# A change to a kernel

A Trainium2 kernel in raw Bass. Each change is traced through the code before it is run; then its result is given, and at the end why.

## The inputs

From the reference program:

~~~python
kernel_name = 'mk_adj_ffn_d1_adj_r2_f8a32e'
_drawn_inputs = setup_inputs
def setup_inputs(seed: int=0):
    np.random.seed(seed)
    _w = jnp.asarray
    def _rec_inputs():
        import jax
        import jax.numpy as jnp
        _gk = jax.random.key(seed)
        x = -0.0005207 + 1.001 * jax.random.normal(jax.random.fold_in(_gk, 1), (2048, 128), jnp.float32)
        _a = jax.random.bernoulli(jax.random.fold_in(_gk, 2), 0.00390625, (2048, 2048))
        _a = jnp.logical_or(_a, jnp.swapaxes(_a, -1, -2))
        _a = jnp.logical_or(_a, jnp.eye(2048, dtype=bool))
        _af = _a.astype(jnp.float32)
        _af = _af * jax.random.uniform(jax.random.fold_in(_gk, 3), (2048, 2048), jnp.float32, 0.05, 1)
        adj = _af
        return (x, adj)
    x, adj = _rec_inputs()
    def _L0_gnn_setup():
        import jax, jax.numpy as jnp
        import numpy as np
        key = jax.random.key(seed)
        k1, k2, k3, k4 = jax.random.split(key, 4)
        N, F_in, F_out = (4096, 128, 128)
        x = jax.random.normal(k1, (N, F_in), dtype=jnp.float32)
        adj = jax.random.uniform(k2, (N, N), dtype=jnp.float32)
        lim = 1.0 / np.sqrt(F_in)
        W = jax.random.uniform(k3, (F_out, F_in), dtype=jnp.float32, minval=-lim, maxval=lim)
        b = jax.random.uniform(k4, (F_out,), dtype=jnp.float32, minval=-lim, maxval=lim)
        return {'x': x, 'adj': adj, 'W': W, 'b': b}
    _L0_gnn_all = _L0_gnn_setup()
    _L0_gnn_in = {k: v for k, v in _L0_gnn_all.items() if k in ('W', 'b')}
    del _L0_gnn_all
    def _L0_ffn_setup():
        import jax, jax.numpy as jnp
        import numpy as np
        D_MODEL = 128
        N_EXPERTS = 16
        HIDDEN = 256
        SCALE = 0.02
        key = jax.random.key(seed)
        ks = jax.random.split(key, 5)
        x = jax.random.normal(ks[0], (4, 4096, D_MODEL), dtype=jnp.float32)
        gate_w = jax.random.normal(ks[1], (D_MODEL, N_EXPERTS), dtype=jnp.float32) * SCALE
        gate_b = jnp.zeros((N_EXPERTS,), dtype=jnp.float32)
        w1 = jax.random.normal(ks[2], (N_EXPERTS, D_MODEL, HIDDEN), dtype=jnp.float32) * SCALE
        w2 = jax.random.normal(ks[3], (N_EXPERTS, D_MODEL, HIDDEN), dtype=jnp.float32) * SCALE
        w3 = jax.random.normal(ks[4], (N_EXPERTS, HIDDEN, D_MODEL), dtype=jnp.float32) * SCALE
        return {'x': x, 'gate_w': gate_w, 'gate_b': gate_b, 'w1': w1, 'w2': w2, 'w3': w3}
    _L0_ffn_all = _L0_ffn_setup()
    _L0_ffn_in = {k: v for k, v in _L0_ffn_all.items() if k in ('gate_w', 'gate_b', 'w1', 'w2', 'w3')}
    del _L0_ffn_all
    return {'x': x, 'adj': adj, 'L0_gnn_W': _L0_gnn_in['W'], 'L0_gnn_b': _L0_gnn_in['b'], 'L0_ffn_gate_w': _L0_ffn_in['gate_w'], 'L0_ffn_gate_b': _L0_ffn_in['gate_b'], 'L0_ffn_w1': _L0_ffn_in['w1'], 'L0_ffn_w2': _L0_ffn_in['w2'], 'L0_ffn_w3': _L0_ffn_in['w3']}
def setup_inputs(seed=0):
    import zlib
    import numpy as np
    out = dict(_drawn_inputs(seed))
    spreads = {'L0_ffn_gate_b': (0.0, 0.8)}
    factors = {'L0_ffn_gate_w': 8.0, 'L0_ffn_w1': 8.0, 'L0_ffn_w2': 8.0, 'L0_ffn_w3': 8.0}
    for name, (base, spread) in spreads.items():
        noise = np.random.default_rng([zlib.crc32(name.encode()), seed]).standard_normal(out[name].shape)
        drawn = base * np.exp(spread * noise) if base else spread * noise
        out[name] = jnp.asarray(drawn.astype(out[name].dtype))
    for name, factor in factors.items():
        out[name] = (out[name] * factor).astype(out[name].dtype)
    return out
~~~

## The kernel

This version passes the check below. Parts that the changes do not touch are left out, as marked.

~~~python
from contextlib import ExitStack
from itertools import count
import numpy as np
import concourse.bass as bass
from concourse import mybir
F32 = mybir.dt.float32
BF16 = mybir.dt.bfloat16
I32 = mybir.dt.int32
U32 = mybir.dt.uint32
ALU = mybir.AluOpType
ACT = mybir.ActivationFunctionType
AX_X = mybir.AxisListType.X
P = 128
BANK = 512
EPS = 1e-5
def graph_moe(nc, x, adj, w_gnn, b_gnn, gate_w, gate_b, w1, w2, w3, out):
    N, D = x.shape
    E, _, HID = w1.shape
    NT = N // P
    TOPK = 2
    RING = 4
    EAGER = BANK // P
    NPAIR = NT // 2
    XG = BANK // D
    NXG = NT // XG
    BLOCKS = BANK // P
    GROUPS = NT // BLOCKS
    HALF = N // 2
    HC = HID // P
    REGION = P + N
    NULL_ROW = E * REGION
    SLOTS = TOPK * N
    NTILE = SLOTS // P + E - 1
    ROW = D + 2
    NTP = NTILE + 1
    assert D == P and HC == 2 and 2 * HID == BANK and NT % RING == 0 and EAGER == RING
    with ExitStack() as ctx:
        def sb(name, shape, dtype=F32):
            return ctx.enter_context(nc.sbuf_tensor(name, shape, dtype))
        def sem(name):
            return ctx.enter_context(nc.semaphore(name))
        x_sorted = nc.dram_tensor("x_sorted", [NULL_ROW + P, ROW], F32, kind="Internal").ap()
        y_tokens = nc.dram_tensor("y_tokens", [SLOTS, D], F32, kind="Internal").ap()
        adjT = sb("adjT", [P, NT * N])
        a_rows = sb("a_rows", [P, RING, N])
        folded = sb("folded", [P, 2, HALF])
        x_mid = sb("x_mid", [P, NT, D])
        support = sb("support", [P, NT, D])
        scaled = sb("scaled", [P, NT, D])
# ... lines 50 to 57 left out
        before = sb("before", [P, P], BF16)
# ... lines 59 to 73 left out
        row_sum = sb("row_sum", [P, NT])
# ... lines 75 to 99 left out
        prior = sb("prior", [NTP, E])
# ... lines 101 to 110 left out
        WROW = BANK + HID
# ... lines 112 to 116 left out
        def over(shape, pattern=None, **sizes):
            nonlocal used
            n = int(np.prod(shape))
            part = late[:, used:used + n]
            used += n
            return part.rearrange(pattern, **sizes) if pattern else part
        acc_sb = over([2, 2, P], "p (c t n) -> p c t n", c=2, t=2)
        rows = over([2, 2, TOPK, ROW], "p (c t k n) -> p c t k n", c=2, t=2, k=TOPK)
# ... lines 125 to 132 left out
        bank = [ctx.enter_context(nc.psum_tensor(f"bank{i}", [P, BANK], F32)) for i in range(8)]
# ... lines 134 to 136 left out
        par_loaded = sem("par_loaded")
        a_loaded = [sem(f"a_loaded{i}") for i in range(RING)]
        x_stat = sem("x_stat")
        x_var_ready = sem("x_var_ready")
# ... lines 141 to 148 left out
        transposed = sem("transposed")
        copied = sem("copied")
        fold_done = sem("fold_done")
        row_step = sem("row_step")
        root_ready = sem("root_ready")
        scale_step = sem("scale_step")
        eager_done = sem("eager_done")
        acc_done = sem("acc_done")
        acc_copied = sem("acc_copied")
        back_psum = sem("back_psum")
        mix_step = sem("mix_step")
        var_ready = sem("var_ready")
        rstd_ready = sem("rstd_ready")
        rows_ready = sem("rows_ready")
        dest_ready = sem("dest_ready")
        rowsT_psum = sem("rowsT_psum")
        rowsT_ready = sem("rowsT_ready")
        logits_psum = sem("logits_psum")
        gap_ready = sem("gap_ready")
        e_ready = sem("e_ready")
        pick_step = sem("pick_step")
        member_ready = sem("member_ready")
        members_ready = sem("members_ready")
        rank_psum = sem("rank_psum")
        gate_step = sem("gate_step")
        slot_ready = sem("slot_ready")
        rows_sent = [sem(f"rows_sent{i}") for i in range(2)]
# ... lines 176 to 197 left out
        NCONST = 14
        serial = count()
        LAG = 3
        FULL = NTILE - LAG
        assert FULL % RING == 0
        def load_values(eng, first, n, most):
            regs = [eng.alloc_register(f"{eng.engine}_entry{i}_{next(serial)}") for i in range(n)]
            eng.load(regs, table[0:1, bass.ds(first, n)])
            return [eng.snap(reg, min_val=0, max_val=most) for reg in regs]
        def steps(eng, step, load_weight_columns=None):
            load = load_weight_columns or (lambda first, n: None)
            head = LAG + RING
            v = load(0, head - 1)
# ... lines 211 to 217 left out
            v = load(NTILE - LAG, LAG)
            for i in range(LAG):
                s = NTILE + i
                step(s, s % RING, s // RING, range(i + 1, LAG + 1), lambda n: v[i + LAG - n])
        block = ctx.enter_context(nc.Block())
        @block.sync
        def _(sp):
            x_v = x.rearrange("(i p) d -> p i d", p=P)
            for g in range(NXG):
                part = slice(g * XG, (g + 1) * XG)
                sp.dma_start(x_mid[:, part], x_v[:, part]).then_inc(x_loaded[g], 16)
            def load_rows(k, u):
                sp.dma_start(a_rows[:, u, :], adj[bass.ds(k * P, P), :]).then_inc(a_loaded[u], 16)
            for u in range(RING):
                load_rows(u, u)
            with sp.Fori(0, NT // RING - 1) as r:
                for u in range(RING):
                    sp.wait_ge(transposed, (RING * r + u + 1) * GROUPS)
                    sp.wait_ge(fold_done, RING * r + u + 1)
                    load_rows(RING * r + u + RING, u)
            sp.wait_ge(consts, NCONST)
            for e in range(E + 1):
                sp.dma_start(x_sorted[e * REGION:e * REGION + P, :], pad[:]).then_inc(pads_sent, 16)
            sp.wait_ge(eager_done, 1)
            sp.wait_ge(acc_done, 1)
            w_v = w_all.rearrange("p (e n) -> p e n", e=E)
            sp.dma_start(w_v[:, :, 0:HID], w1.rearrange("e d h -> d e h")).then_inc(w_loaded, 16)
            sp.dma_start(w_v[:, :, HID:BANK], w2.rearrange("e d h -> d e h")).then_inc(w_loaded, 16)
            for c in range(HC):
                sp.dma_start(w_v[:, :, BANK + c * D:BANK + (c + 1) * D],
                             w3[:, c * P:(c + 1) * P, :].rearrange("e h d -> h e d")).then_inc(w_loaded, 16)
            for i in range(2):
                sp.wait_ge(rows_sent[i], 16 * 2 * TOPK * NPAIR // 2)
            sp.wait_ge(pads_sent, 16 * (E + 1))
            sp.wait_ge(table_ready, 1)
            def load_tile(first, u):
                sp.dma_start(xg[:, u, :], x_sorted[bass.ds(first, P), :]).then_inc(xg_loaded[u], 16)
            first = load_values(sp, 0, RING, NULL_ROW)
            for t in range(RING):
                load_tile(first[t], t)
            rounds = NTILE // RING
            with sp.Fori(0, rounds - 1) as r:
                first = load_values(sp, RING * r + RING, RING, NULL_ROW)
                for u in range(RING):
                    sp.wait_ge(meta_ready, RING * r + u + 1)
                    load_tile(first[u], u)
            first = load_values(sp, RING * rounds, NTILE - RING * rounds, NULL_ROW)
            for t in range(RING * rounds, NTILE):
                sp.wait_ge(meta_ready, t - RING + 1)
                load_tile(first[t % RING], t % RING)
            for u in range(RING):
                sp.wait_ge(y_sent[u], 16 * len(range(u, NTILE, RING)))
            z_dram = y_tokens.rearrange("(i p k) d -> p i (k d)", p=P, k=TOPK)
            for q in range(RING):
                part = slice(q * NT // RING, (q + 1) * NT // RING)
                sp.dma_start(z_buf[:, part].rearrange("p i k d -> p i (k d)"), z_dram[:, part]).then_inc(z_loaded[q], 16)
            out_v = out.rearrange("(i p) d -> p i d", p=P)
            for q in range(RING):
                part = slice(q * NT // RING, (q + 1) * NT // RING)
                sp.wait_ge(out_ready, q + 1)
                sp.dma_start(out_v[:, part], x_mid[:, part]).then_inc(out_sent, 16)
            sp.wait_ge(out_sent, 16 * RING)
        @block.gpsimd
        def _(pool):
# ... lines 282 to 293 left out
            nc.gpsimd.memset(zeros_e[:], 0.0).then_inc(consts, 1)
            exact = dict(allow_small_or_imprecise_dtypes=True)
            nc.gpsimd.iota(iota_e[:], pattern=[[1, E]], base=0, channel_multiplier=0, **exact).then_inc(consts, 1)
            nc.gpsimd.iota(region_row[:], pattern=[[REGION, E]], base=P, channel_multiplier=0, **exact).then_inc(consts, 1)
# ... lines 298 to 301 left out
            nc.gpsimd.iota(pad[:, D + 1:ROW].bitcast(I32), pattern=[[0, 1]], base=SLOTS, channel_multiplier=0).then_inc(consts, 1)
            def x_root(g):
                pool.wait_ge(x_var_ready, g + 1)
                part = slice(g * XG, (g + 1) * XG)
                nc.gpsimd.tensor_tensor(x_rstd[:, part], x_var[:, part], minus_half[:, part],
                                        ALU.pow).then_inc(x_rstd_ready, 1)
            def fold(k, u, q, first=False):
                pool.wait_ge(a_loaded[u], 16 * (q + 1))
                if not first:
                    pool.wait_ge(row_step, 3 * (k - 1) - 2)
                nc.gpsimd.tensor_tensor(folded[:, u % 2, :], a_rows[:, u, 0:HALF], a_rows[:, u, HALF:N],
                                        ALU.add).then_inc(fold_done, 1)
            def take_root(k):
                pool.wait_ge(row_step, 3 * k + 3)
                nc.gpsimd.tensor_tensor(root[:, bass.ds(k, 1)], degree[:, bass.ds(k, 1)],
                                        minus_half[:, 0:1], ALU.pow).then_inc(root_ready, 1)
            pool.wait_ge(consts, 2)
            x_root(0)
            x_root(1)
            for k in range(RING):
                fold(k, k, 0, first=k < 2)
                if k == 0:
                    x_root(2)
                    x_root(3)
                else:
                    take_root(k - 1)
            with pool.Fori(0, NT // RING - 1) as r:
                for u in range(RING):
                    fold(RING * r + (RING + u), u, r + 1)
                    take_root(RING * r + (RING + u - 1))
            take_root(NT - 1)
            def pair_root(c):
                pool.wait_ge(var_ready, c + 1)
                nc.gpsimd.tensor_tensor(rstd[:], var[:], minus_half[:, 0:2], ALU.pow).then_inc(rstd_ready, 1)
            def send_rows(c, u):
                pool.wait_ge(slot_ready, c + 1)
                pool.wait_ge(dest_ready, c + 1)
                for t in range(2):
                    for k in range(TOPK):
                        nc.gpsimd.indirect_dma_start(
                            x_sorted, bass.IndirectOffsetOnAxis(ap=slot[:, u, k, t:t + 1], axis=0),
                            rows[:, u, t, k, :], None).then_inc(rows_sent[u], 16)
            pair_root(0)
            for c in range(NPAIR):
                if c + 1 < NPAIR:
                    pair_root(c + 1)
                send_rows(c, c % 2)
# ... lines 349 to 355 left out
        def _(pe):
            pe.wait_ge(consts, 3)
            pe.wait_ge(par_loaded, 16 * 4)
            nc.tensor.transpose(bank[4][:, 0:P], w_nat[:], ident[:])
            nc.tensor.matmul(bank[4][:, P:P + D], ones_row[:], b_row[:], start=True, stop=True).then_inc(wb_psum, 1)
            def support_transpose(g):
                pe.wait_ge(xn_ready, (g + 1) * XG)
                if g >= 2:
                    pe.wait_ge(xnt_ready, g - 1)
                for i in range(XG):
                    mm = nc.tensor.transpose(bank[5 + g % 2][:, i * P:(i + 1) * P], support[:, g * XG + i, :], ident[:])
                mm.then_inc(xnt_psum, 1)
            def support_product(g):
                pe.wait_ge(xnt_ready, g + 1)
                if g == 0:
                    pe.wait_ge(wb_ready, 2)
                else:
                    pe.wait_ge(sup_ready, g)
                for i in range(XG):
                    mm = nc.tensor.matmul(bank[7][:, i * D:(i + 1) * D], xn_t[:, g % 2, i * P:(i + 1) * P], w_t[:],
                                          start=True, stop=True)
                mm.then_inc(sup_psum, 1)
            blocks = adjT[:].rearrange("p (i j n) -> p i j n", i=NT, j=NT)
            def transpose_rows(k, u, q, first=False):
                pe.wait_ge(a_loaded[u], 16 * (q + 1))
                for g in range(GROUPS):
                    if not first:
                        pe.wait_ge(copied, (k - 1) * GROUPS + g + 1)
                    for j in range(BLOCKS):
                        at = (g * BLOCKS + j) * P
                        mm = nc.tensor.transpose(bank[g][:, j * P:(j + 1) * P], a_rows[:, u, at:at + P], ident[:])
                    mm.then_inc(transposed, 1)
            def eager(j, u, start=False, stop=False):
                pe.wait_ge(scale_step, 3 * j + 2)
                mm = nc.tensor.matmul(bank[4][:], scaled_now[:, u, :], blocks[:, 0:EAGER, j, :],
                                      start=start, stop=stop)
                if stop:
                    mm.then_inc(eager_done, 1)
            def eager_at(j, u):
                pe.wait_ge(scale_step, 3 * j + 2)
                v = adjT[:, 0:EAGER * N].rearrange("p (i m) -> p i m", i=EAGER)
                nc.tensor.matmul(bank[4][:], scaled_now[:, u, :], v[:, :, bass.ds(j * P, P)],
                                 start=False, stop=False)
            support_transpose(0)
            for k in range(RING):
                transpose_rows(k, k, 0, first=k == 0)
                if k + 1 < NXG:
                    support_transpose(k + 1)
                support_product(k)
            pe.wait_ge(copied, RING * GROUPS)
            for j in range(RING - 1):
                eager(j, j, start=j == 0)
            with pe.Fori(0, NT // RING - 1) as r:
                for u in range(RING):
                    transpose_rows(RING * r + (RING + u), u, r + 1)
                    eager_at(RING * r + (RING + u - 1), (u - 1) % RING)
            eager(NT - 1, RING - 1, stop=True)
            def gather(c, lo, hi):
                acc = bank[c % 2]
                if lo == 0 and c >= 4:
                    pe.wait_ge(acc_copied, c - 1)
                for j in range(lo, hi):
                    mm = nc.tensor.matmul(acc[:, 0:2 * P], scaled[:, j, :], blocks[:, 2 * c:2 * c + 2, j, :],
                                          start=j == 0, stop=j == NT - 1)
                if hi == NT:
                    mm.then_inc(acc_done, 1)
            def back(c):
                pe.wait_ge(acc_copied, c + 1)
                for t in range(2):
                    mm = nc.tensor.transpose(bank[2][:, t * P:(t + 1) * P], acc_sb[:, c % 2, t, :], ident[:])
                mm.then_inc(back_psum, 1)
            def turn_rows(c):
                pe.wait_ge(rows_ready, c + 1)
                for t in range(2):
                    mm = nc.tensor.transpose(bank[3][:, t * P:(t + 1) * P], rows[:, c % 2, t, 0, 0:D], ident[:])
                mm.then_inc(rowsT_psum, 1)
            def logits(c):
                pe.wait_ge(rowsT_ready, c + 1)
                for t in range(2):
                    o = bank[5][:, t * E:(t + 1) * E]
                    nc.tensor.matmul(o, xT2[:, c % 2, t, :], gate_sb[:], start=True, stop=False)
                    mm = nc.tensor.matmul(o, ones_row[:], gate_b_row[:], start=False, stop=True)
                mm.then_inc(logits_psum, 1)
            def ranks(c):
                pe.wait_ge(member_ready, c + 1)
                if c:
                    pe.wait_ge(members_ready, 2 * c)
                for t in range(2):
                    o = bank[6][:, t * E:(t + 1) * E]
                    nc.tensor.matmul(o, ones_row[:], region_row[:], start=True, stop=False)
                    nc.tensor.matmul(o, ones[:], members[:, c % 2, :], start=False, stop=False)
                    if t:
                        nc.tensor.matmul(o, ones[:], member[:, c % 2, 0, :], start=False, stop=False)
                    mm = nc.tensor.matmul(o, before[:], member[:, c % 2, t, :], start=False, stop=True)
                mm.then_inc(rank_psum, 1)
            pe.wait_ge(scale_step, 3 * NT)
            pe.wait_ge(consts, NCONST)
            back(0)
            gather(2, 0, 4)
            turn_rows(0)
            gather(2, 4, 6)
            logits(0)
            gather(2, 6, 8)
            back(1)
            ranks(0)
            gather(2, 8, 12)
            turn_rows(1)
            gather(2, 12, 14)
            logits(1)
            gather(2, 14, 16)
            for c in range(2, NPAIR - 1):
                back(c)
                ranks(c - 1)
                gather(c + 1, 0, 7)
                turn_rows(c)
                gather(c + 1, 7, 11)
                logits(c)
                gather(c + 1, 11, NT)
            back(NPAIR - 1)
            ranks(NPAIR - 2)
            turn_rows(NPAIR - 1)
            logits(NPAIR - 1)
            ranks(NPAIR - 1)
            pe.wait_ge(members_ready, 2 * NPAIR)
            nc.tensor.matmul(bank[4][0:NTP, 0:E], ones[:, 0:NTP], members[:, NPAIR % 2, :],
                             start=True, stop=True).then_inc(count_psum, 1)
            pe.wait_ge(tab_step, 14)
            for n in range(2):
                mm = nc.tensor.matmul(bank[7][0:1, n * NTP:(n + 1) * NTP], table_col[:, n:n + 1],
                                      ident[0:NTP, 0:NTP], start=True, stop=True)
            mm.then_inc(tab_psum, 1)
            pe.wait_ge(table_ready, 1)
            pe.wait_ge(w_loaded, 16 * 4)
            def step(s, u, q, stages, at):
                if 0 in stages:
                    pe.wait_ge(xg_loaded[u], 16 * (q + 1))
                    nc.tensor.transpose(bank[u % 2][:, 0:P], xg[:, u, 0:D], ident[:]).then_inc(xgT_psum, 1)
                if 1 in stages:
                    v = (u - 1) % 2
                    pe.wait_ge(xgT_ready, s)
                    nc.tensor.matmul(bank[2 + v][:], xgT[:, v, :], w_all[:, bass.ds(at(1), BANK)],
                                     start=True, stop=True).then_inc(h_psum, 1)
                if 2 in stages:
                    v = u % 2
                    pe.wait_ge(hid_ready, s - 1)
                    for c in range(HC):
                        mm = nc.tensor.transpose(bank[4 + v][:, c * P:(c + 1) * P], hid[:, v, c * P:(c + 1) * P],
                                                 ident[:])
                    mm.then_inc(hidT_psum, 1)
                if 3 in stages:
                    v = (u - 3) % 2
                    pe.wait_ge(hidT_ready, s - 2)
                    if 2 not in stages:
                        pe.wait_ge(y_ready, s - 4)
                    for c in range(HC):
                        mm = nc.tensor.matmul(bank[6 + v][:, 0:D], hidT[:, v, c * P:(c + 1) * P],
                                              w_all[:, bass.ds(at(3) + (BANK + c * D), D)], start=c == 0, stop=c == HC - 1)
                    mm.then_inc(y_psum, 1)
            steps(pe, step, lambda first, n: load_values(pe, first + NTP, n, (E - 1) * WROW))
        @block.scalar
        def _(act):
# ... lines 517 to 523 left out
            def copy_xn(g):
                act.wait_ge(xnt_psum, g + 1)
                if g >= 2:
                    act.wait_ge(sup_psum, g - 1)
                nc.scalar.copy(xn_t[:, g % 2, :], bank[5 + g % 2][:]).then_inc(xnt_ready, 1)
            def copy_rows(k):
                for g in range(GROUPS):
                    act.wait_ge(transposed, k * GROUPS + g + 1)
                    nc.scalar.copy(adjT[:, bass.ds(k * N + g * BANK, BANK)], bank[g][:]).then_inc(copied, 1)
            copy_xn(0)
            for k in range(RING):
# ... lines 535 to 537 left out
            with act.Fori(0, NT - RING) as k:
                copy_rows(RING + k)
            def copy_acc(c):
                if c >= 2:
                    act.wait_ge(back_psum, c - 1)
                if c < 2:
                    act.wait_ge(eager_done, 1)
                    src = bank[4][:, c * 2 * P:(c + 1) * 2 * P]
                else:
                    act.wait_ge(acc_done, c - 1)
                    src = bank[c % 2][:, 0:2 * P]
                nc.scalar.copy(acc_sb[:, c % 2].rearrange("p t n -> p (t n)"), src).then_inc(acc_copied, 1)
            def route(c):
                if c >= 2:
                    act.wait_ge(rows_sent[c % 2], 16 * 2 * TOPK * (c // 2))
                nc.scalar.copy(rows[:, c % 2, :, :, D + 1].bitcast(I32), dest[:, 2 * c:2 * c + 2, :]).then_inc(dest_ready, 1)
                act.wait_ge(rowsT_psum, c + 1)
                nc.scalar.copy(xT2[:, c % 2].rearrange("p t n -> p (t n)"), bank[3][:, 0:2 * P]).then_inc(rowsT_ready, 1)
                act.wait_ge(gap_ready, c + 1)
                nc.scalar.activation(e_gap[:], gap[:], ACT.Exp).then_inc(e_ready, 1)
            act.wait_ge(consts, NCONST)
            copy_acc(0)
            copy_acc(1)
            for c in range(NPAIR):
                route(c)
                if c >= 1 and c + 1 < NPAIR:
                    copy_acc(c + 1)
            def step(s, u, q, stages, at):
                if 1 in stages:
                    v = (u - 1) % 2
                    act.wait_ge(h_psum, s)
                    nc.scalar.activation(sil[:, v, :], bank[2 + v][:, 0:HID], ACT.Silu).then_inc(sil_ready, 1)
                if 2 in stages:
                    v = u % 2
                    act.wait_ge(hidT_psum, s - 1)
                    nc.scalar.copy(hidT[:, v, :], bank[4 + v][:, 0:HID]).then_inc(hidT_ready, 1)
            steps(act, step)
        @block.vector
        def _(dve):
            def x_moments(g):
                at = 2 * XG * g
                dve.wait_ge(x_loaded[g], 16)
                for n in range(XG):
                    nc.vector.bn_stats(x_stats[:, g * XG + n, :], x_mid[:, g * XG + n, :]).then_inc(x_stat, 1)
                for n in range(XG):
                    dve.wait_ge(x_stat, at + n + 1)
                    nc.vector.bn_aggr(x_mv[:, g * XG + n, :], x_stats[:, g * XG + n, :]).then_inc(x_stat, 1)
                dve.wait_ge(x_stat, at + 2 * XG)
                part = slice(g * XG, (g + 1) * XG)
                nc.vector.tensor_scalar(x_var[:, part], x_mv[:, part, 1], EPS, None, ALU.add).then_inc(x_var_ready, 1)
            def normalise_x(g):
                dve.wait_ge(x_rstd_ready, g + 1)
                for i in range(g * XG, (g + 1) * XG):
                    nc.vector.tensor_scalar(support[:, i, :], x_mid[:, i, :], x_mv[:, i, 0:1], x_rstd[:, i:i + 1],
                                            ALU.subtract, ALU.mult).then_inc(xn_ready, 1)
            def add_b(g):
                dve.wait_ge(sup_psum, g + 1)
                dve.wait_ge(wb_ready, 2)
                nc.vector.tensor_tensor(support[:, g * XG:(g + 1) * XG, :],
                                        bank[7][:].rearrange("p (i d) -> p i d", d=D),
                                        b_all[:].unsqueeze(1).to_broadcast([P, XG, D]), ALU.add).then_inc(sup_ready, 1)
            def sum_rows(k, u):
                dve.wait_ge(fold_done, k + 1)
                col = bass.ds(k, 1)
                nc.vector.tensor_reduce(row_sum[:, col], folded[:, u % 2, :], AX_X, ALU.add).then_inc(row_step, 1)
                dve.wait_ge(row_step, 3 * k + 1)
                nc.vector.tensor_scalar(no_degree[:, col], row_sum[:, col], -1.0, None, ALU.is_equal).then_inc(row_step, 1)
                dve.wait_ge(row_step, 3 * k + 2)
                nc.vector.scalar_tensor_tensor(out=degree[:, col], in0=row_sum[:, col], scalar=1.0,
                                               in1=no_degree[:, col], op0=ALU.add, op1=ALU.add).then_inc(row_step, 1)
            def scale_rows(k, u, first=False):
                col = bass.ds(k, 1)
                dve.wait_ge(root_ready, k + 1)
                if isinstance(k, int) and k < NXG:
                    dve.wait_ge(sup_ready, k + 1)
                nc.vector.tensor_tensor(dinv[:, col], root[:, col], no_degree[:, col], ALU.subtract).then_inc(scale_step, 1)
                dve.wait_ge(scale_step, 3 * k + 1)
                if not first:
                    dve.wait_ge(transposed, k * GROUPS + 1)
                nc.vector.tensor_scalar(scaled_now[:, u, :], support[:, bass.ds(k, 1), :].rearrange("p a d -> p (a d)"),
                                        dinv[:, col], None, ALU.mult).then_inc(scale_step, 1)
                dve.wait_ge(scale_step, 3 * k + 2)
                nc.vector.tensor_copy(scaled[:, bass.ds(k, 1), :].rearrange("p a d -> p (a d)"),
                                      scaled_now[:, u, :])
                nc.vector.scalar_tensor_tensor(
                    out=x_mid[:, bass.ds(k, 1), :].rearrange("p a d -> p (a d)"), in0=scaled_now[:, u, :],
                    scalar=dinv[:, col], in1=x_mid[:, bass.ds(k, 1), :].rearrange("p a d -> p (a d)"),
                    op0=ALU.mult, op1=ALU.add).then_inc(scale_step, 1)
            x_moments(0)
            x_moments(1)
            normalise_x(0)
            x_moments(2)
            normalise_x(1)
            x_moments(3)
            for k in range(RING):
                sum_rows(k, k)
                if k < 2:
                    normalise_x(k + 2)
                add_b(k)
                if k:
                    scale_rows(k - 1, k - 1, first=True)
            with dve.Fori(0, NT // RING - 1) as r:
                for u in range(RING):
                    sum_rows(RING * r + (RING + u), u)
                    k = RING * r + (RING + u - 1)
                    scale_rows(k, (u - 1) % RING)
            scale_rows(NT - 1, RING - 1)
            def mix(c):
                dve.wait_ge(back_psum, c + 1)
                for t in range(2):
                    i = 2 * c + t
                    nc.vector.scalar_tensor_tensor(out=x_mid[:, i, :], in0=bank[2][:, t * P:(t + 1) * P],
                                                   scalar=dinv[:, i:i + 1], in1=x_mid[:, i, :],
                                                   op0=ALU.mult, op1=ALU.add).then_inc(mix_step, 1)
                for t in range(2):
                    dve.wait_ge(mix_step, 6 * c + 1 + t)
                    nc.vector.bn_stats(stats[:, t, :], x_mid[:, 2 * c + t, :]).then_inc(mix_step, 1)
                for t in range(2):
                    dve.wait_ge(mix_step, 6 * c + 3 + t)
                    nc.vector.bn_aggr(mv[:, t, :], stats[:, t, :]).then_inc(mix_step, 1)
                dve.wait_ge(mix_step, 6 * c + 6)
                nc.vector.tensor_scalar(var[:], mv[:, :, 1], EPS, None, ALU.add).then_inc(var_ready, 1)
            def fill_rows(c):
                dve.wait_ge(rstd_ready, c + 1)
                if c >= 2:
                    dve.wait_ge(rows_sent[c % 2], 16 * 2 * TOPK * (c // 2))
                for k in range(TOPK):
                    for t in range(2):
                        v = nc.vector.tensor_scalar(rows[:, c % 2, t, k, 0:D], x_mid[:, 2 * c + t, :], mv[:, t, 0:1],
                                                    rstd[:, t:t + 1], ALU.subtract, ALU.mult)
                    if k == 0:
                        v.then_inc(rows_ready, 1)
            def choose(c):
                at = 6 * c
                dve.wait_ge(logits_psum, c + 1)
                for t in range(2):
                    nc.vector.max(best[:, t, :], bank[5][:, t * E:(t + 1) * E]).then_inc(pick_step, 1)
                dve.wait_ge(pick_step, at + 2)
                nc.vector.tensor_tensor(gap[:], best[:, :, 1], best[:, :, 0], ALU.subtract).then_inc(gap_ready, 1)
                for t in range(2):
                    v = nc.vector.max_index(best_at[:, t, :], best[:, t, :], bank[5][:, t * E:(t + 1) * E])
                v.then_inc(pick_step, 1)
                dve.wait_ge(pick_step, at + 3)
                for k in range(TOPK):
                    v = nc.vector.tensor_tensor(chosen[:, k], iota_e[:].unsqueeze(1).to_broadcast([P, 2, E]),
                                                best_at[:, :, k:k + 1].to_broadcast([P, 2, E]), ALU.is_equal)
                v.then_inc(pick_step, 1)
                dve.wait_ge(pick_step, at + 4)
                nc.vector.tensor_tensor(member[:, c % 2], chosen[:, 0], chosen[:, 1], ALU.add).then_inc(member_ready, 1)
                dve.wait_ge(member_ready, c + 1)
                nc.vector.tensor_tensor(members[:, 2, :], members[:, c % 2, :], member[:, c % 2, 0, :],
                                        ALU.add).then_inc(members_ready, 1)
                dve.wait_ge(members_ready, 2 * c + 1)
                nc.vector.tensor_tensor(members[:, (c + 1) % 2, :], members[:, 2, :], member[:, c % 2, 1, :],
                                        ALU.add).then_inc(members_ready, 1)
                dve.wait_ge(e_ready, c + 1)
                nc.vector.tensor_scalar(e_sum[:], e_gap[:], 1.0, None, ALU.add).then_inc(pick_step, 1)
                dve.wait_ge(pick_step, at + 5)
                nc.vector.reciprocal(rows[:, c % 2, :, 0, D], e_sum[:]).then_inc(pick_step, 1)
            def place(c):
                dve.wait_ge(pick_step, 6 * c + 6)
                nc.vector.tensor_tensor(rows[:, c % 2, :, 1, D], e_gap[:], rows[:, c % 2, :, 0, D], ALU.mult)
                dve.wait_ge(rank_psum, c + 1)
                for k in range(TOPK):
                    v = nc.vector.tensor_tensor(picked[:, k], chosen[:, k],
                                                bank[6][:, 0:2 * E].rearrange("p (t e) -> p t e", t=2), ALU.mult)
                v.then_inc(gate_step, 1)
                dve.wait_ge(gate_step, 2 * c + 1)
                nc.vector.tensor_reduce(slot_f[:], picked[:], AX_X, ALU.add).then_inc(gate_step, 1)
                dve.wait_ge(gate_step, 2 * c + 2)
                nc.vector.tensor_copy(slot[:, c % 2], slot_f[:]).then_inc(slot_ready, 1)
            dve.wait_ge(consts, NCONST)
            dve.wait_ge(scale_step, 3 * NT)
            for c in range(NPAIR):
                mix(c)
                if c:
                    place(c - 1)
                fill_rows(c)
                choose(c)
            place(NPAIR - 1)
            chain = [0]
            def link(v):
                chain[0] += 1
                v.then_inc(tab_step, 1)
                dve.wait_ge(tab_step, chain[0])
            dve.wait_ge(count_psum, 1)
            link(nc.vector.tensor_copy(cnt[:], bank[4][0:NTP, 0:E]))
            link(nc.vector.tensor_scalar(cnt_up[:], cnt[:], float(P - 1), None, ALU.add))
            link(nc.vector.tensor_scalar(tiles_i[:], cnt_up[:], P.bit_length() - 1, None, ALU.arith_shift_right))
            link(nc.vector.tensor_copy(tiles_f[:], tiles_i[:]))
            link(nc.vector.tensor_tensor_scan(upto[:], tiles_f[:], zeros_e[:], 0.0, ALU.add, ALU.add))
            link(nc.vector.tensor_tensor(prior[:], upto[:], tiles_f[:], ALU.subtract))
            link(nc.vector.scalar_tensor_tensor(out=end_row[:], in0=prior[:], scalar=float(P), in1=cnt[:],
                                                op0=ALU.mult, op1=ALU.add))
            link(nc.vector.tensor_tensor(end_row[:], end_row[:], region_col[:], ALU.add))
            link(nc.vector.tensor_scalar(passed[:], upto[:], tile_no[:], 0.0, ALU.is_le, ALU.add, accum_out=n_passed[:]))
            link(nc.vector.scalar_tensor_tensor(out=is_own[:], in0=prior[:], scalar=tile_no[:], in1=passed[:],
                                                op0=ALU.is_le, op1=ALU.subtract))
            link(nc.vector.scalar_tensor_tensor(out=end_row[:], in0=is_own[:], scalar=1.0, in1=end_row[:],
                                                op0=ALU.mult, op1=ALU.mult, accum_out=start_sum[:]))
            link(nc.vector.tensor_scalar(live[:], n_passed[:], float(E), None, ALU.is_lt))
            link(nc.vector.tensor_scalar(start_sum[:], start_sum[:], tile_row[:], float(-NULL_ROW), ALU.subtract, ALU.add))
            nc.vector.tensor_scalar(table_col[:, 0:1], start_sum[:], live[:], float(NULL_ROW), ALU.mult, ALU.add)
            nc.vector.tensor_scalar(table_col[:, 1:2], n_passed[:], float(E - 1), float(WROW), ALU.min,
                                    ALU.mult).then_inc(tab_step, 1)
            dve.wait_ge(tab_psum, 1)
            nc.vector.tensor_copy(table[:], bank[7][0:1, 0:2 * NTP]).then_inc(table_ready, 1)
            def step(s, u, q, stages, at):
                if 0 in stages:
                    dve.wait_ge(xgT_psum, s + 1)
                    nc.vector.tensor_copy(xgT[:, u % 2, :], bank[u % 2][:, 0:P]).then_inc(xgT_ready, 1)
                    if not isinstance(s, int) or s >= RING:
                        dve.wait_ge(y_ready, s - LAG)
                    nc.vector.tensor_copy(meta[:, u, :], xg[:, u, D:ROW]).then_inc(meta_ready, 1)
                if 1 in stages:
                    v = (u - 1) % 2
                    dve.wait_ge(sil_ready, s)
                    nc.vector.tensor_tensor(hid[:, v, :], sil[:, v, :], bank[2 + v][:, HID:BANK],
                                            ALU.mult).then_inc(hid_ready, 1)
                if 3 in stages:
                    v, w = (u - 3) % 2, (u - 3) % RING
                    dve.wait_ge(y_psum, s - 2)
                    if not isinstance(s, int) or s - LAG >= RING:
                        dve.wait_ge(y_sent[w], 16 * (q_of(s, q, u)))
                    dve.wait_ge(meta_ready, s - 2)
                    nc.vector.tensor_copy(y_dest[:, w, :], meta[:, w, 1:2])
                    nc.vector.tensor_scalar(y_out[:, w, :], bank[6 + v][:, 0:D], meta[:, w, 0:1], None,
                                            ALU.mult).then_inc(y_ready, 1)
            def q_of(s, q, u):
                return q - (1 if u < LAG else 0)
            steps(dve, step)
            per = NT // RING
            for q in range(RING):
                part = slice(q * per, (q + 1) * per)
                dve.wait_ge(z_loaded[q], 16)
                nc.vector.tensor_tensor(z_buf[:, part, 0, :], z_buf[:, part, 0, :], z_buf[:, part, 1, :],
                                        ALU.add).then_inc(z_sum, 1)
                dve.wait_ge(z_sum, q + 1)
                nc.vector.tensor_tensor(x_mid[:, part, :], x_mid[:, part, :], z_buf[:, part, 0, :],
                                        ALU.add).then_inc(out_ready, 1)
_INS = ["x", "adj", "L0_gnn_W", "L0_gnn_b", "L0_ffn_gate_w", "L0_ffn_gate_b", "L0_ffn_w1", "L0_ffn_w2", "L0_ffn_w3"]
def kernel(**inputs):
# ... lines 780 to 783 left out
    for name in _INS:
        a = np.ascontiguousarray(inputs[name])
        arrays[f"in_{name}"] = a
        args.append(nc.dram_tensor(f"in_{name}", a.shape, mybir.dt.from_np(a.dtype), kind="ExternalInput").ap())
    out = nc.dram_tensor("out", inputs["x"].shape, F32, kind="ExternalOutput").ap()
# ... lines 789 to 792 left out
~~~

## The check

Each version is built for the chip and then run in the instruction-level simulator with its race detector on. The run must end, and the outputs must be finite and agree with the reference within bounds. A version can fail by a data race, a semaphore race, a deadlock, NaN or inf, wrong values, a read of memory that it has not written, or a refusal by the build. The simulator fills memory that was never written with NaN and refuses most reads of bytes that still belong to an earlier tile.

## Change 1, to the kernel above

~~~diff
--- before.py
+++ after.py
@@ -233,7 +233,10 @@
             with sp.Fori(0, NT // RING - 1) as r:
                 for u in range(RING):
                     sp.wait_ge(transposed, (RING * r + u + 1) * GROUPS)
-                    sp.wait_ge(fold_done, RING * r + u + 1)
+                    if u:
+                        sp.wait_ge(fold_done, RING * r + u)
+                    else:
+                        sp.wait_ge(row_step, 3 * RING * r + 1)
                     load_rows(RING * r + u + RING, u)
             sp.wait_ge(consts, NCONST)
             for e in range(E + 1):
@@ -318,13 +321,11 @@
             pool.wait_ge(consts, 2)
             x_root(0)
             x_root(1)
-            for k in range(RING):
-                fold(k, k, 0, first=k < 2)
-                if k == 0:
-                    x_root(2)
-                    x_root(3)
-                else:
-                    take_root(k - 1)
+            x_root(2)
+            x_root(3)
+            for k in range(1, RING):
+                fold(k, k, 0, first=k < 3)
+                take_root(k - 1)
             with pool.Fori(0, NT // RING - 1) as r:
                 for u in range(RING):
                     fold(RING * r + (RING + u), u, r + 1)
@@ -403,13 +404,12 @@
                     support_transpose(k + 1)
                 support_product(k)
             pe.wait_ge(copied, RING * GROUPS)
-            for j in range(RING - 1):
+            for j in range(RING - 2):
                 eager(j, j, start=j == 0)
             with pe.Fori(0, NT // RING - 1) as r:
                 for u in range(RING):
                     transpose_rows(RING * r + (RING + u), u, r + 1)
-                    eager_at(RING * r + (RING + u - 1), (u - 1) % RING)
-            eager(NT - 1, RING - 1, stop=True)
+                    eager_at(RING * r + (RING + u - 2), (u - 2) % RING)
             def gather(c, lo, hi):
                 acc = bank[c % 2]
                 if lo == 0 and c >= 4:
@@ -448,27 +448,48 @@
                         nc.tensor.matmul(o, ones[:], member[:, c % 2, 0, :], start=False, stop=False)
                     mm = nc.tensor.matmul(o, before[:], member[:, c % 2, t, :], start=False, stop=True)
                 mm.then_inc(rank_psum, 1)
-            pe.wait_ge(scale_step, 3 * NT)
+            pe.wait_ge(copied, NT * GROUPS)
             pe.wait_ge(consts, NCONST)
+            gather(2, 0, 10)
+            eager(NT - 2, RING - 2)
+            eager(NT - 1, RING - 1, stop=True)
+            gather(2, 10, 11)
             back(0)
-            gather(2, 0, 4)
+            gather(2, 11, NT)
+            gather(3, 0, 1)
             turn_rows(0)
-            gather(2, 4, 6)
+            gather(3, 1, 2)
+            back(1)
+            gather(3, 2, 3)
             logits(0)
-            gather(2, 6, 8)
-            back(1)
+            gather(3, 3, 7)
+            back(2)
             ranks(0)
-            gather(2, 8, 12)
+            gather(3, 7, 8)
             turn_rows(1)
-            gather(2, 12, 14)
+            gather(3, 8, 10)
             logits(1)
-            gather(2, 14, 16)
-            for c in range(2, NPAIR - 1):
+            gather(3, 10, NT)
+            ranks(1)
+            turn_rows(2)
+            gather(4, 0, 2)
+            logits(2)
+            gather(4, 2, 3)
+            back(3)
+            gather(4, 3, 6)
+            ranks(2)
+            gather(4, 6, 10)
+            turn_rows(3)
+            gather(4, 10, 12)
+            logits(3)
+            gather(4, 12, NT)
+            for c in range(4, NPAIR - 1):
+                gather(c + 1, 0, 1)
                 back(c)
                 ranks(c - 1)
-                gather(c + 1, 0, 7)
+                gather(c + 1, 1, 8)
                 turn_rows(c)
-                gather(c + 1, 7, 11)
+                gather(c + 1, 8, 11)
                 logits(c)
                 gather(c + 1, 11, NT)
             back(NPAIR - 1)
@@ -597,9 +618,13 @@
                                         bank[7][:].rearrange("p (i d) -> p i d", d=D),
                                         b_all[:].unsqueeze(1).to_broadcast([P, XG, D]), ALU.add).then_inc(sup_ready, 1)
             def sum_rows(k, u):
-                dve.wait_ge(fold_done, k + 1)
                 col = bass.ds(k, 1)
-                nc.vector.tensor_reduce(row_sum[:, col], folded[:, u % 2, :], AX_X, ALU.add).then_inc(row_step, 1)
+                if isinstance(k, int) and k == 0:
+                    dve.wait_ge(a_loaded[0], 16)
+                    nc.vector.tensor_reduce(row_sum[:, col], a_rows[:, 0, :], AX_X, ALU.add).then_inc(row_step, 1)
+                else:
+                    dve.wait_ge(fold_done, k)
+                    nc.vector.tensor_reduce(row_sum[:, col], folded[:, u % 2, :], AX_X, ALU.add).then_inc(row_step, 1)
                 dve.wait_ge(row_step, 3 * k + 1)
                 nc.vector.tensor_scalar(no_degree[:, col], row_sum[:, col], -1.0, None, ALU.is_equal).then_inc(row_step, 1)
                 dve.wait_ge(row_step, 3 * k + 2)
@@ -634,13 +659,14 @@
                 if k < 2:
                     normalise_x(k + 2)
                 add_b(k)
-                if k:
-                    scale_rows(k - 1, k - 1, first=True)
+                if k >= 2:
+                    scale_rows(k - 2, k - 2, first=True)
             with dve.Fori(0, NT // RING - 1) as r:
                 for u in range(RING):
                     sum_rows(RING * r + (RING + u), u)
-                    k = RING * r + (RING + u - 1)
-                    scale_rows(k, (u - 1) % RING)
+                    k = RING * r + (RING + u - 2)
+                    scale_rows(k, (u - 2) % RING)
+            scale_rows(NT - 2, RING - 2)
             scale_rows(NT - 1, RING - 1)
             def mix(c):
                 dve.wait_ge(back_psum, c + 1)
~~~

### Trace

1. The diff, hunk by hunk.
- sync: the refill of `a_rows` waits for `fold_done` at one less, and for `row_step` when u is 0.
- gpsimd: all four `x_root` calls come first; row 0 is no longer folded; `first=k < 3`.
- tensor, loop: `eager` trails by two rows instead of one.
- tensor, tail: `scale_step` 3*NT becomes `copied` NT*GROUPS; `gather`, `back`, `turn_rows`, `logits` and `ranks` are reordered over banks 0 to 6.
- vector: `sum_rows(0)` reduces `a_rows[:, 0, :]` directly; others wait for `fold_done` k; `scale_rows` trails by two rows.
- The scalar block has no hunk.
Sizes: NT=16, RING=4, GROUPS=4, NPAIR=8.

2. Refill of `a_rows`. Fold k now brings `fold_done` to k. For r=0, u=1, row 1 in slot 1 must be folded: the wait is `fold_done` 1, correct. For r=2, u=3, row 11 needs 11 and the wait is 11. For u=0 and r=0, `row_step` 1 is the completion of the reduce that reads row 0. For u=0, r=1, `row_step` 13 is the reduce of row 4, which waited for `fold_done` 4. The transposes are covered by `transposed` 4*(row+1). Every reader of the slot is finished before its refill.

3. Does `folded` get overwritten early? Row 1 uses half 1 and row 2 uses half 0, both for the first time, matching `first=k < 3`. Row 3 waits for `row_step` 3*2-2 = 4, the reduce of row 1. Row 15 waits for 40, the reduce of row 13. The two halves are safe.

4. The new operand of `sum_rows(0)`: a [P, 2048] SBUF fp32 tile on VectorE reduced along the free axis into one column, after `a_loaded[0]` 16. This is legal and written. The +1 that `fold` never added is not missing, since fold is a plain add of halves. The `row_step` count stays three per row.

5. Could moving `x_root(2)` and `x_root(3)` forward block the start? They need `x_var_ready` 3 and 4, and VectorE issues `x_moments(2)` and `x_moments(3)` after `normalise_x(0)` and `normalise_x(1)`, which need only roots 1 and 2. `sum_rows(0)` needs no fold. Then `take_root(0)` needs `row_step` 3. No cycle exists there.

6. `scaled_now` with lag two. In the vector loop r=0, u=0 gives row 2 in slot (0-2)%4 = 2; at r=2, u=3 it gives row 13 in slot 1. The tensor loop has the same indices. For row 6, slot 2 was read by eager 2, and the writer waits for `transposed` 25, the first group of row 6. The tensor order is transpose row 5, eager 3, transpose row 6, and the Trainium skill's TensorE page says matmuls complete in program order, so eager 2 is done. Rows 14 and 15 wait for 57 and 61, both reachable inside the loop. The write-after-read is closed.

7. `support` reads. Rows 2 to 13 have no `sup_ready` wait. `add_b(3)` is followed by `scale_rows(1)`, whose first instruction increments `scale_step` and is waited for at 4. VectorE is a strict FIFO and the wait is on an instruction behind `add_b(3)`, so the earlier write is finished before row 2 is read. Groups 0 to 3 are settled.

8. The removed `pe.wait_ge(scale_step, 3 * NT)`. `gather(2, 0, 10)` reads `scaled` rows 0 to 9. `eager_at(13)` has waited for 41, past row 12's final count of 39, so these rows are written; `copied` 64 covers `adjT`. What about row 15? `eager(15)` waits for 47. The copy into `scaled[:, 15]` is issued only after VectorE itself sees 47, and its completion is signalled by 48. `gather(2, 11, NT)` reads row 15 behind only `back(0)`, that is `acc_copied` 1; ScalarE's `copy_acc(0)` waits for `eager_done`, which carries nothing past 47. So nothing orders this read after the copy, though in time the copy has the eager matmul and the ScalarE copy of bank 4 as slack. This is a fault by ordering.

9. PSUM bank 4 and the weight load. The weight load still waits for `eager_done` and `acc_done` 1, and `gather(2)` is still the first to finish. `copy_acc(0)` and `copy_acc(1)` read bank 4 after `eager_done`. The line that defines `w_all` is left out; the waits before its load are unchanged in meaning.

10. The tail order against ScalarE. The tensor queue now runs: `back(0)`, `turn_rows(0)`, `back(1)`, `logits(0)`, `gather(3, 3, 7)`, `back(2)`, `ranks(0)`, `gather(3, 7, 8)`, `turn_rows(1)`.
`back(0)` needs `acc_copied` 1 and `back(1)` needs 2, both given before any `route`. `back(2)` executes `pe.wait_ge(acc_copied, c + 1)`, that is 3. Who gives the third? ScalarE's printed order is `copy_acc(0)`, `copy_acc(1)`, then for c=0 `route(0)` and no copy (`c >= 1` fails), then for c=1 `route(1)` followed by `copy_acc(2)`.
`route(1)` contains `act.wait_ge(rowsT_psum, c + 1)`, that is 2. `rowsT_psum` is incremented once by each `turn_rows`; the second comes from `turn_rows(1)`, which stands behind `back(2)` on the tensor queue.

11. Can anything else break this ring? `acc_copied` is incremented only in `copy_acc`, and `rowsT_psum` only in `turn_rows`. Both engines take their waits in program order. Before the change `back(2)` came after `turn_rows(1)` and `logits(1)`, so the third copy was reachable. Now TensorE holds at `acc_copied` 2 of 3 while ScalarE holds at `rowsT_psum` 1 of 2. VectorE may finish `mix(1)` and `choose(0)`, but then `choose(1)` needs `logits(1)`. The stall occurs on every schedule.

12. Weighing. The `scaled[:, 15]` read is unordered but has slack in time; a detector might name it first. The cycle between `back(2)` and `route(1)` does not depend on timing and prevents the run from ending. The forecast is a deadlock, with the data race as the lesser possibility.

Verdict before the run: it deadlocks (chance of passing: 2 in 100).

### Result

The version failed with a data race.

~~~text
RaceCondition: Single-core race (core 0)
READ(scaled) without proper synchronization with prior op WRITE(scaled) which is DVE instruction #167, but this READ is only synchronized with DVE instructions through #166.
Prior Instruction I-2293 : DVE TensorCopy wait:S[scale_step]>=47 out=[dt.float32@scaled_set+1920:[[2048, 128], [1, 128]]] in=[dt.float32@scaled_now_set+384:[[512, 128], [1, 128]]] 
Current Instruction I-1091 :  PE Matmult out=[dt.float32@bank0_set:[[512, 128], [1, 256]]] in=[dt.float32@adjT_set+10112:[[32768, 128], [2048, 2], [1, 128]], dt.float32@scaled_set+1920:[[2048, 128], [1, 128]]] start_tensor_calc=False stop_tensor_calc=True tile_size=(128, 128) tile_position=(0, 0)  update:S[acc_done]++1
~~~

## Trying a fix

Step 8 found it: I-1091 in `gather(2, 11, NT)` reads `scaled` row 15, synchronized through DVE #166, not I-2293, #167. Waiting for `scale_step` 48 there preserves the earlier gathers. Steps 10 and 11 found the cycle also to mend: `back(2)` must follow `logits(1)`.

~~~diff
--- before.py
+++ after.py
@@ -456,4 +456,5 @@
             gather(2, 10, 11)
             back(0)
+            pe.wait_ge(scale_step, 3 * NT)
             gather(2, 11, NT)
             gather(3, 0, 1)
@@ -464,5 +465,4 @@
             logits(0)
             gather(3, 3, 7)
-            back(2)
             ranks(0)
             gather(3, 7, 8)
@@ -471,4 +471,5 @@
             logits(1)
             gather(3, 10, NT)
+            back(2)
             ranks(1)
             turn_rows(2)
~~~

Count 48 follows the row 15 copy and needs only transposes already issued. With `back(2)` behind `logits(1)`, `route(1)` can finish and supply `acc_copied` 3; `rows_ready` 2, taken by `turn_rows(1)`, also protects bank 2 from overwriting during `mix(1)`. Later backs already follow the needed logits. The remaining risk is an overlap in left-out allocations or another hidden ordering fault; the printed counts favour a pass. Chance of passing: 90 in 100.

The patched version passed the check.

The run confirms that the patched version ends without a reported race; it was not run on a chip. No run tested the wait or the move of `back(2)` alone. The patch cures both faults and gives up the early place of `back(2)`. ScalarE could instead run `copy_acc(2)` before `route(1)`, but an early `back(2)` would then need its own wait for `mix(1)` to finish reading bank 2.

## Why change 1 failed

The deciding rule is that order between engines comes only through semaphores; the Trainium skill's architecture page calls unsynced access to the same memory a real hazard. The deleted `pe.wait_ge(scale_step, 3 * NT)` had protected the read. For the second fault, two in-order queues that each wait for an increment behind the other's wait cannot move.

On a chip the read may be stale, although the matmul, the ScalarE copy and the transposes give slack (not run). Such a chip run would in any case hang later at `back(2)`.

The trace in hindsight. Step 8 found the exact pair. Step 12 rightly allowed that "a detector might name it first", but went wrong in putting the cycle above the race on the ground of slack in time. The detector judges semaphore order, not elapsed time. In the tensor order `gather(2, 11, NT)` stands before `back(2)`, so the race is met before the queue can stall.

The cycle of steps 10 and 11 follows from the code, though no run shows it: the first run stopped at the race, and the patched version removes both. There `back(2)` stands behind `logits(1)`, so `route(1)` can finish and `copy_acc(2)` can give `acc_copied` 3.

Step 11 misplaces VectorE's stop. After `mix(1)` comes `place(0)`, which waits for `rank_psum` 1, and `ranks(0)` is behind `back(2)`. VectorE halts there and never reaches `choose(1)`.

Step 7 says rows 2 to 13 lack a `sup_ready` wait. Rows 14 and 15 lack it too, since `k < NXG` fails; its ordering argument covers them as well.

To carry over. When a full wait before a consumer is replaced by waits inherited from another consumer, compare the count reached with the last write of every buffer read, here 47 against 48. When two faults are found on one engine's queue, as here, rank them by which comes first in that engine's program order, and give no credit for time slack under a detector that follows semaphores.
